# A change to a kernel

A Trainium2 kernel in Tile. Each change is traced through the code before it is run; then its result is given, and at the end why.

## The kernel

This version passes the check below. Parts that the changes do not touch are left out, as marked.

~~~python
from contextlib import ExitStack
import concourse.bass as bass
import concourse.tile as tile
from concourse import mybir
from concourse.bass import ds, ts
from concourse.masks import make_identity
from concourse._compat import with_exitstack
F32 = mybir.dt.float32
I32 = mybir.dt.int32
AF = mybir.ActivationFunctionType
ALU = mybir.AluOpType
AX = mybir.AxisListType
# ... lines 13 to 27 left out
):
    nc = tc.nc
    B, C, T = x.shape
    KC = C // P
# ... lines 32 to 34 left out
    small = ctx.enter_context(tc.tile_pool(name="small", bufs=3))
# ... lines 36 to 43 left out
    def matmul(*args, **kw):
        tc.keep_in_program_order(nc.tensor.matmul(*args, **kw))
    def transpose(*args):
        tc.keep_in_program_order(nc.tensor.transpose(*args))
# ... lines 48 to 55 left out
    products = {n: dram.tile([C, C], F32, name=f"product_{n}") for n in "mz"}
    weights = {"q": w[0], "k": w[1], "v": w[2], "p": w[3], **products}
    class GroupNorm:
# ... lines 59 to 62 left out
        def half_stats(self, c, half, xh):
            if self.st[c] is None:
                self.st[c] = small.tile([P, 2, 6], F32, tag="bnst", bufs=8, name=f"bnst_{self.uid}_{c}")
            stats = nc.vector.bn_stats(self.st[c][:, half, :], xh)
            if self.pinned:
                tc.keep_in_program_order(stats)
# ... lines 69 to 77 left out
        def group_mean(self, ps):
            mean, var = self.mv[:, :, 0], self.mv[:, :, 1]
            self.over_group(ps, mean)
# ... lines 81 to 83 left out
            nc.vector.tensor_sub(d, mean, self.gmean)
# ... lines 85 to 88 left out
        def affine(self, ps):
# ... lines 90 to 100 left out
        def apply(self, engine, dst, src, c):
            s, b = self.s[:, c : c + 1], self.b[:, c : c + 1]
            if engine is nc.scalar:
                tc.keep_in_program_order(nc.scalar.activation(dst, src, AF.Identity, bias=b, scale=s))
            else:
                engine.tensor_scalar(dst, src, s, b, ALU.mult, ALU.add)
    def left_sums(lo, hi, s124, add, sub):
# ... lines 108 to 110 left out
        steps = [lambda j=j: add(s1[j], a21[j], a22[j]) for j in range(n)]
        steps += [lambda j=j: sub(s2[j], s1[j], a11[j]) for j in range(n)]
        steps += [lambda j=j: sub(a21[j], a11[j], a21[j]) for j in range(n)]
        steps += [lambda j=j: sub(s4[j], a12[j], s2[j]) for j in range(n)]
        return {1: a11, 2: a12, 3: s4, 4: a22, 5: s1, 6: s2, 7: a21}, steps
    def right_sums(lo, hi, t124, sub):
# ... lines 117 to 119 left out
        steps = [lambda j=j: sub(t1[j], b12[j], b11[j]) for j in range(n)]
        steps += [lambda j=j: sub(t2[j], b22[j], t1[j]) for j in range(n)]
        steps += [lambda j=j: sub(b12[j], b22[j], b12[j]) for j in range(n)]
        steps += [lambda j=j: sub(t4[j], b21[j], t2[j]) for j in range(n)]
        return {1: b11, 2: b21, 3: b22, 4: t4, 5: t1, 6: t2, 7: b12}, steps
    def main_path(ctx):
        big = ctx.enter_context(tc.tile_pool(name="big", bufs=NBIG))
        wpool = ctx.enter_context(tc.tile_pool(name="wpool", bufs=3))
        upool = ctx.enter_context(tc.tile_pool(name="upool", bufs=1))
        rpool = ctx.enter_context(tc.tile_pool(name="rpool", bufs=2))
# ... lines 130 to 140 left out
        def acc_tile(name):
            return ps_acc.tile([P, HT], F32, tag="acc", name=name)
# ... lines 143 to 155 left out
            return t
        background = []
        def run_background(n):
            for _ in range(min(n, len(background))):
                background.pop(0)()
        def all_background():
            run_background(len(background))
        tail = []
        def finish():
            while tail:
                tail.pop(0)()
        def wino(uid, mm, done, middle=(6, 2, 5, 7), hooks=(), after=(), back=2, early=None):
            hooks = list(hooks)
            ps, t1, u2, u3 = {}, {}, {}, {}
            bank = {1: "a", 2: "a", 6: "b", 7: "b", 4: "b", 5: "c", 3: "c"}
            def u_tile(what, i):
                return upool.tile([P, HT], F32, tag=f"{what}{i}", bufs=2 if what == "t" else 1, name=f"{what}{i}_{uid}")
            def upper(t, i, what):
                t[i] = u_tile(what, i)
                nc.vector.tensor_add(t[i], ps["b", i], t1[i])
            def step(p):
                n = bank[p]
                for i in range(2):
                    start = (n, i) not in ps
                    if start:
                        ps[n, i] = ps_pools["abc".index(n)].tile([P, HT], F32, tag="ps", name=f"ps{n}{i}_{uid}")
                    mm(p, i, ps[n, i], start)
                    if p == 1:
                        t1[i] = u_tile("t", i)
                        nc.scalar.copy(t1[i], ps["a", i])
                    elif p == 2:
                        done(i, 0, 0, ps["a", i], None)
                    elif p == 6:
                        upper(u2, i, "u")
                    elif p == 7:
                        upper(u3, i, "w")
                        done(i, 1, 1, ps["c", i], u3[i])
                    elif p == 4:
                        if early:
                            early(i, u2[i])
                        done(i, 1, 0, ps["b", i], t1[i])
                    elif p == 3:
                        done(i, 0, 1, ps["c", i], u2[i])
                run_background(back)
                for f in hooks.pop(0) if hooks else ():
                    f()
            step(1)
            finish()
# ... lines 204 to 209 stand in the diff
        def prepare(n):
            t = wpool.tile([P, 7, 2, C // 2], F32, tag="w", name=f"prepare_{n}")
            half = lambda kh, mh: weights[n][ts(kh, C // 2), ts(mh, C // 2)].rearrange("(k p) m -> p k m", p=P)
            f = weight_factors(t)
            for p, kh, mh in ((1, 0, 0), (7, 0, 1), (4, 1, 1), (2, 1, 0)):
                load = nc.sync.dma_start(f[p], half(kh, mh))
                if n == "v":
                    tc.keep_in_program_order(load)
            _, steps = left_sums(
                [(f[1], f[7])], [(f[2], f[4])], (lambda j: f[5], lambda j: f[6], lambda j: f[3]),
                lambda *a: tc.keep_in_program_order(nc.vector.tensor_add(*a)),
                lambda *a: tc.keep_in_program_order(nc.vector.tensor_sub(*a)),
            )
            return t, steps
        def keep(n, t):
            return nc.sync.dma_start(wdram[n], t)
        wdram2 = {n: dram.tile([P, 7, 7, P], F32, name=f"sums2_{n}") for n in "qkmvpz"}
        def second_sums(n, t, engine, pin=lambda ins: ins, inside=True):
            quarter = lambda k, i: t[:, :, k, ts(i, P)]
            a11, a21, a12, a22 = quarter(0, 0), quarter(0, 1), quarter(1, 0), quarter(1, 1)
            if inside:
                s3 = a21
                s1, s2, s4 = (big_tile(f"prepare2_{n}_{i}", (P, 7, P)) for i in range(3))
            else:
                u = wpool.tile([P, 4, 7, P], F32, tag="w", name=f"prepare2_{n}")
                s1, s2, s3, s4 = (u[:, i, :, :] for i in range(4))
            f2 = (a11, a12, s4, a22, s1, s2, s3)
            def store():
                for j, f in enumerate(f2):
                    pin(nc.sync.dma_start(wdram2[n][:, :, j, :], f))
            return lambda p, j: f2[j - 1][:, ORDER.index(p), :], [
                *(
                    lambda dst=dst, x=x, y=y, op=op: tc.keep_in_program_order(engine.tensor_tensor(dst, x, y, op))
                    for dst, x, y, op in (
                        (s1, a21, a22, ALU.add), (s2, s1, a11, ALU.subtract), (s3, a11, a21, ALU.subtract),
                        (s4, a12, s2, ALU.subtract),
                    )
                ),
                store,
            ]
        def keep2(n, t):
            for f in second_sums(n, t, nc.gpsimd, inside=False)[1]:
                f()
        twice = {n: [(n, 0), (n, 1)] for n in wdram2}
# ... lines 254 to 266 stand in the diff
                    i = n[1]
                    t = t[:, : 4 - i]
                    pin(nc.sync.dma_start(t, wdram2[n[0]][:, 4 * i : 4 + 3 * i]))
                else:
                    t = t.rearrange("p (i k m) -> p i k m", i=7, k=2)
                    pin(nc.sync.dma_start(t, wdram[n]))
                loaded.append((n, t))
        def weight_part(n):
            name, t = loaded.pop(0)
            assert name == n
            return t
        def weight(n):
            return weight_factors(weight_part(n))
        def image_factors(h, uid, sub=nc.vector.tensor_sub):
            tiles = [pair_tile(f"t{i}_{uid}") for i in (1, 2, 4)]
            halves = lambda t: (t[:, :HT], t[:, HT:])
            return right_sums(
                [halves(t) for t in h[:2]], [halves(t) for t in h[2:]],
                [lambda j, t=t: t[:, j, :] for t in tiles], sub,
            )
        def by_channel(wf, hf, uid, done, **kw):
            def mm(p, i, ps, start):
# ... lines 289 to 294 stand in the diff
                dst = out[oc][:, ts(c, HT)]
                if u is None:
                    nc.scalar.activation(dst, ps, AF.Identity, bias=bias[:, oc : oc + 1])
                else:
                    nc.vector.scalar_tensor_tensor(dst, ps, bias[:, oc : oc + 1], u, ALU.add, ALU.add)
            return done
        def channel_tiles(name):
            return [big_tile(f"{name}_{c}") for c in range(KC)]
        def conv(wf, hf, bias, name, **kw):
            out = channel_tiles(name)
            by_channel(wf, hf, name, biased(out, bias), **kw)
            return out
        def inner_factors(hf, uid, pin=lambda ins: ins, engine=nc.gpsimd):
            f, steps = {}, []
            for p in ORDER:
                t = big_tile(f"inner{p}_{uid}", (P, 4, 2 * P))
                t1, t2, t3, t4 = (t[:, i, :] for i in range(4))
                b11, b12, b21, b22 = (hf[p][k][:, ts(i, 2 * P)] for k in range(2) for i in range(2))
                f[p] = {1: b11, 2: b21, 3: b22, 4: t4, 5: t1, 6: t2, 7: t3}
                def make(engine=engine, ops=((t1, b12, b11), (t2, b22, t1), (t3, b22, b12), (t4, b21, t2))):
                    for dst, x, y in ops:
                        pin(engine.tensor_tensor(dst, x, y, ALU.subtract))
                steps.append(make)
            return f, steps
        def query_factors(f, uid):
            t = big_tile(f"inner_{uid}", (P, 4, 2 * P))
            s1, s2, s3, s4 = (t[:, i, :] for i in range(4))
            a11, a21, a12, a22 = (f[k][:, ts(i, 2 * P)] for k in range(2) for i in range(2))
            for dst, x, y, op in (
                (s1, a21, a22, ALU.add), (s2, s1, a11, ALU.subtract), (s3, a11, a21, ALU.subtract),
                (s4, a12, s2, ALU.subtract),
            ):
                tc.keep_in_program_order(nc.gpsimd.tensor_tensor(dst, x, y, op))
            return {1: a11, 2: a12, 3: s4, 4: a22, 5: s1, 6: s2, 7: s3}
        def inner_steps(uid, parity, k, mm, add, y, x, extra, after7, final, early=(), defer=None, flush=None, between=(), order=None):
            ps, tmp = {}, {}
            def bank(n):
                ps[n] = ps_pools["abc".index(n)].tile([P, 2, 2 * P], F32, tag="ps", name=f"ps{n}_{uid}")[:, :k, :]
            def keep_tmp(what, tag):
                tmp[what] = upool.tile([P, 2, 2 * P], F32, tag=f"{tag}{parity}", name=f"{what}_{uid}")[:, :k, :]
                return tmp[what]
            def put(dst, n, at):
                if x is None:
                    (d,) = dst
                    nc.scalar.copy(d, ps[n])
                else:
                    add(dst, ps[n], x(*at))
            def step(j):
                if j == 1:
                    bank("a")
                    mm(ps["a"], 1, True)
                    bank("b")
                    nc.scalar.copy(ps["b"], ps["a"])
                elif j == 6:
                    mm(ps["b"], 6, False)
                    put([keep_tmp("u2", "u")], "b", (0, 1))
                    while flush:
                        flush.pop(0)()
# ... lines 353 to 357 left out
                elif j == 5:
                    bank("c")
# ... lines 360 to 370 left out
                elif j == 4:
                    mm(ps["b"], 4, False)
                    if defer is None:
                        put(y(1, 0), "b", (1, 0))
                    else:
                        add(y(1, 0), ps["b"], x(1, 0), (0,))
                        defer.append(lambda: add(y(1, 0), ps["b"], x(1, 0), (1,)))
                    extra(1, 0, True, True)
                run_background(1)
            def run():
                if order is None:
                    step(1)
                    finish()
                    steps = [6, 5, *between, 2, 7] if between else [6, 2, 5, 7]
                else:
                    three, four, *rest = tail
                    tail.clear()
                    steps = [{-3: three, -4: four}.get(j, j) for j in order] + rest
                for g in early:
                    g()
                for j in steps:
# ... lines 392 to 394 left out
                tail.extend([lambda: step(3), lambda: step(4)])
                tail.extend(final)
            return step, run
        def conv2(n, f, bias, name, hooks=(), after=(), by_tokens=False, alone=False, own=None):
            out = channel_tiles(name)
            hooks = list(hooks)
# ... lines 401 to 407 left out
            def add(dst, ps, x, parts=None):
                n = max(len(dst), len(x))
                pin = (lambda ins: ins) if parts is None or 0 in parts else tc.keep_in_program_order
                for i in range(n) if parts is None else parts:
# ... lines 412 to 417 left out
                    else:
                        pin(nc.vector.tensor_add(d, psi, xi))
# ... lines 420 to 422 left out
            def biased_half(i, c):
                if bias is not None:
                    for r in range(2):
                        oc = 2 * i + r
                        t = out[oc][:, ts(c, HT)]
                        tc.keep_in_program_order(nc.scalar.activation(t, t, AF.Identity, bias=bias[:, oc : oc + 1]))
            def pair(s, products, y, x, final, **kw):
                def written(r, cc):
                    to = blocks(y, r, cc)
                    if s < 3 or bias is None:
# ... lines 433 to 438 left out
                def mm(ps, j, start):
                    for i, p in enumerate(products):
                        wt = weight_of(i, j)
                        if not by_tokens:
                            matmul(ps[:, i, :], wt, f[p][j], start=start and i == 0, stop=True, skip_group_check=True)
                            continue
                        for h in range(2):
                            matmul(
                                ps[:, i, ts(h, P)], f[p][j][:, ts(h, P)], wt,
# ... lines 448 to 455 left out
                return inner_steps(
                    f"{name}_{s}", s % 2, len(products), mm, add, written, x and (lambda *at: blocks(x, *at)),
                    extra, hooks[s] if s < len(hooks) else (), final, (), **kw,
                )
            second = []
            load = [] if own else [load_weight]
            weights2 = [] if own else [weight_part((n, 0))]
            pair(0, (1, 5), [(1, 0), (1, 1)], None, [])[1]()
            pair(
                1, (2, 6), [(0, 0), (0, 1)], [(1, 0), (1, 0)], [*load, lambda: biased_half(0, 0)], defer=second,
            )[1]()
            if not own:
                weights2.append(weight_part((n, 1)))
            ahead, end = pair(
                3, (3, 4), [(0, 1), (1, 0)], [(0, 1), (1, 0)], [*load, *after],
# ... lines 471 to 477 left out
        def reciprocals(totals, uid, across, direct=None):
            n = len(totals)
            sums = acc_tile(f"sums_{uid}")[:, : n * 2 * P].rearrange("p (t a b) -> p t a b", t=n, a=2)
            for t in range(n):
                for i in range(4):
                    matmul(
                        sums[ts(i, 32), t, :, :], ones, totals[t][:, :, ts(i, P)],
# ... lines 485 to 488 left out
            line = rpool.tile([P, 2, 2, P], F32, tag="line", bufs=1, name=f"line_{uid}")[:, :n]
            queue = direct or nc.sync
            lines = lambda d: d.rearrange("t j i n -> i (t j) n"), line[0:P:32].rearrange("p t a b -> p (t a) b")
            if direct:
                nc.vector.reciprocal(line, sums)
                queue.dma_start(lines[0](rows), lines[1])
            else:
                nc.vector.tensor_copy(line, sums)
# ... lines 497 to 515 left out
        def attention0(b, q, k, v, a, extra, store=None):
            n = 0
            scaled, totals, behind = [], [], []
            for hp in range(KC):
                for tb in (0, 1) if hp < KC - 1 or store else (1, 0):
# ... lines 521 to 523 left out
                    for s in range(NS):
# ... lines 525 to 532 left out
                        nc.scalar.activation(e, sc, AF.Exp, scale=(C // 8) ** -0.5)
# ... lines 534 to 537 left out
                        es.append(e)
                    for f in extra.pop(0) if extra else ():
# ... lines 540 to 547 left out
                    after = extra.pop(0) if extra else []
# ... lines 549 to 555 left out
                    nc.scalar.copy(dst, av)
                    totals.append(total)
# ... lines 558 to 563 left out
                    direct = store is None and (hp, tb) == (KC - 1, 0)
                    engine = nc.gpsimd if hp == KC - 1 and not direct else nc.vector
                    scaled = []
                    def scale(hp=hp, dst=dst, totals=totals, uid=uid, direct=direct, engine=engine, scaled=scaled):
                        r = reciprocals(totals, uid, False, nc.scalar if direct else None)
                        scaled.append(lambda: tc.keep_in_program_order(engine.tensor_tensor(dst, dst, r, ALU.mult)))
                        if store:
                            scaled.append(lambda: store(hp))
                    totals = []
                    if store and hp == KC - 1:
                        behind.append(scale)
# ... lines 575 to 578 left out
        def scores1(f, gf, gsteps, first, uid, stats):
            scale = C**-0.5
# ... lines 581 to 589 left out
            def more(dst, x, y, r, cc):
                tc.keep_in_program_order(
# ... lines 592 to 596 left out
            def add_up(r, c):
                engine = nc.gpsimd if r == c else nc.vector
                on = lambda *a: lambda: tc.keep_in_program_order(engine.tensor_tensor(*a, ALU.add))
# ... lines 600 to 603 left out
            def product(s, p, y, x, before, small, after7=(), final=()):
                def mm(ps, j, start):
                    for i in range(2):
                        matmul(
                            ps[:, i, :], f[p][j][:, ts(i, P)], g2[p][j], start=start and i == 0, stop=True, skip_group_check=True
                        )
                def extra(r, cc, read, written):
                    if p == 6 and written:
                        more((0, 1), (1, 0), (1, 1), r, cc)
                    if p == 7 and written:
                        more((1, 1), (1, 0), (1, 1), r, cc)
                _, run = inner_steps(
                    f"{uid}_{s}", s % 2, 2, mm, add, lambda *at: blocks(y, *at), x and (lambda *at: blocks(x, *at)),
                    extra, after7, final, [lambda: background.extend(small), *(lambda q=q: factors(q) for q in before)],
                )
                run()
            product(0, 1, (1, 0), None, [2], stats[:3] + gsteps[:2])
            product(1, 2, (0, 0), (1, 0), [5], gsteps[2:4], (), [lambda: exps(0, 0)])
            product(2, 5, (1, 1), None, [6, 4], gsteps[4:] + stats[3:5])
            product(3, 6, (1, 0), (1, 0), [7, 3], [])
            product(4, 7, (1, 0), (1, 0), [], stats[5:7])
            product(5, 3, (0, 1), (0, 1), [], stats[7:10] + add_up(0, 0), [lambda: exps(1, 1)], [lambda: exps(0, 1)])
            product(
# ... lines 627 to 631 left out
            on = lambda *a: lambda: tc.keep_in_program_order(nc.gpsimd.tensor_tensor(*a))
            steps = [
# ... lines 634 to 639 left out
            return total, {p: [x[:, i, :] for x in fs[p] for i in range(2)] for p in fs}, steps
        def values1(b, zf, ef, r, xt, uid, hooks):
            last = b == B - 1
            def mm(p, i, ps, start):
                cut = 2 if last and (p, i) == (3, 1) else 1
                for part in range(cut):
                    cols = ts(part, HT // cut)
                    for k in range(4):
                        matmul(
                            ps[:, cols], zf[p][i][:, ts(k, P)], ef[p][k][:, cols],
                            start=start and k == 0, stop=k == 3, skip_group_check=True,
                        )
            def added(xh, o, oc, pin=lambda ins: ins):
                pin(nc.vector.scalar_tensor_tensor(xh, o, obias[1][:, oc : oc + 1], xh, ALU.add, ALU.add))
            def early(i, u):
                xh = xt[i][:, ts(1, HT)]
                nc.vector.tensor_mul(u, u, r[:, 1, :])
                added(xh, u, i)
            def done(i, row, c, ps, u):
                oc = 2 * row + i
                xh = xt[oc][:, ts(c, HT)]
                dst = out[b, oc * P : (oc + 1) * P, ts(c, HT)]
                if last and (row, c) == (0, 1):
                    cut = 2 if i == 1 else 1
                    for part in range(cut):
                        cols = ts(part, HT // cut)
                        nc.vector.tensor_mul(ps[:, cols], ps[:, cols], r[:, c, cols])
                        nc.vector.tensor_add(xh[:, cols], ps[:, cols], xh[:, cols])
                        nc.sync.dma_start(dst[:, cols], xh[:, cols])
                    return
                o = acc_tile(f"o_{uid}_{oc}_{c}") if (row, c) == (1, 1) else ps
                if u is not None:
                    nc.vector.tensor_add(o, ps, u)
                pin = tc.keep_in_program_order if (row, c) == (0, 0) else lambda ins: ins
                pin(nc.vector.tensor_mul(o, o, r[:, c, :]))
                added(xh, o, oc, pin)
                nc.sync.dma_start(dst, xh)
            wino(f"av_{uid}", mm, done, middle=(2, 5, 6, 7), hooks=hooks, back=4, early=early if last else None)
        def norm_hooks(norm, uid):
            return [
                [], [all_background], [lambda: norm.group_mean(acc_tile(f"gmean_{uid}")[:, :KC])],
                [lambda: norm.affine(acc_tile(f"gvar_{uid}")[:, :KC])],
            ]
        def by_head(v):
            return lambda s, head: v[head // 2][:, s * P + head % 2 * 64 : s * P + head % 2 * 64 + 64]
        def raw(n, i):
            ts_ = [pair_tile(f"raw{n}_{h}") for h in range(2)]
            for kc in range(KC):
                nc.sync.dma_start(ts_[kc // 2][:, kc % 2, :], w[i, ts(kc, P), :])
            return [ts_[kc // 2][:, kc % 2, :] for kc in range(KC)]
        def ps_tile(n, name):
            return acc_tile(name) if n == "acc" else ps_pools["abc".index(n)].tile([P, HT], F32, tag="ps", name=name)
        def spread(f, n):
# ... lines 693 to 721 stand in the diff
            for kc in range(KC):
                for i, (m, vec) in enumerate(lhs):
                    matmul(ps[32 * i : 32 * i + 1, :], pcol(vec, kc), m[kc], start=(kc == 0), stop=(kc == KC - 1))
            row = big_tile("bias_rows")
            rows = dram.tile([n, C], F32, name="bias_rows_dram")
            for i in range(n):
                nc.vector.tensor_copy(row[32 * i : 32 * i + 1, :C], ps[32 * i : 32 * i + 1, :])
            nc.sync.dma_start(rows, row[0 : 32 * n : 32, :C])
            cols = const.tile([P, n, KC], F32, name="bias_cols")
            for i in range(n):
                nc.sync.dma_start(cols[:, i, :], rows[i].rearrange("(c p) -> p c", p=P))
            return [cols[:, i, :] for i in range(n)]
        def prologue():
            ident.append(rpool.tile([P, 2, 2, P], F32, tag="line", bufs=1, name="ident")[:, 0, 0, :])
            make_identity(nc, ident[0])
            raw_k = raw("k", 5)
            raw_q = raw("q", 4)
            h0 = [load_x(0, c, "h0") for c in range(KC)]
            first = {n: prepare(n) for n in "qk"}
# ... lines 741 to 747 stand in the diff
            hf, steps = image_factors(h0, "h0_0")
            def normed():
                norm.affine(acc_tile("gvar_0_0")[:, :KC])
                for c in range(KC):
                    norm.apply(nc.scalar if c % 2 else nc.gpsimd, h0[c], h0[c], c)
            product(
                wq, wk, "m", {6: lambda: norm.group_mean(acc_tile("gmean_0_0")[:, :KC]), 8: normed},
            )
            for f in first["q"][1]:
                f()
            inner, ih = inner_factors(hf, "h0_0", tc.keep_in_program_order)
            background.extend([*steps, *first["k"][1], ih[6], *ih[:6]])
            q = conv(weight_factors(first["q"][0]), hf, pcols("bq0"), "q0_0", middle=(2, 5, 6, 7), back=4)
            finish()
            all_background()
            wv = natural(raw_v, "v", ("a", "acc"))
            wk2, k_sums = second_sums("k", first["k"][0], nc.vector)
            for f in k_sums[:4]:
                f()
            bias = bias_products([(wk, "bq1"), (raw_p, "bv1"), (raw_p0, "bv0")])
            norm1, x1, made = GroupNorm(0, "0_1", halves=True), [load_x(1, c, "x1") for c in range(KC)], {}
            for f in (k_sums[4], *first["v"][1]):
# ... lines 770 to 776 stand in the diff
                for f in made[n][1]:
                    f()
            wv2, v_sums = second_sums("v", first["v"][0], nc.gpsimd)
            _, q_sums = second_sums("q", first["q"][0], nc.gpsimd)
            k = conv2(
                "k", inner, None, "k0_0",
                [v_sums, [*q_sums, lambda: ready("m")], [], [lambda: sum_up("m")]], own=wk2,
            )
            m_sums = second_sums("m", made["m"][0], nc.gpsimd)[1]
            v = conv2(
# ... lines 787 to 803 stand in the diff
                ],
            }
            return by_head(v), q, k, norm1, later
        psum_pools("first", 2)
        v, q, k, norm0, later = prologue()
        spills = {}
        def load_again(b, c, what):
            t = big_tile(f"{what}_{b}_{c}")
            nc.sync.dma_start(t, spills[b][c])
            return t
        def begun(load, norm, b, what):
            t = [None] * KC
            def start(c):
                t[c] = load(b, c, what)
            return (
                t, [lambda c=c: start(c) for c in range(KC)],
                [lambda c=c: norm.apply(nc.scalar, t[c], t[c], c) for c in range(KC)],
            )
        here = lambda *t: tc.keep_in_program_order(nc.vector.tensor_sub(*t))
        def factors_ahead(h, loads, applies, uid):
            made, hooks = {}, [[] for _ in range(5)]
            def begin():
                for f in loads:
                    f()
                hf, t = image_factors(h, uid, here)
                made["inner"], inner = inner_factors(hf, uid)
                hooks[1] += applies[:1]
                hooks[2] += [applies[1], inner[0], *t[:2]]
                hooks[3] += [*applies[2:], inner[1], *t[2:]]
                hooks[4] += [*inner[2:4], lambda: background.extend(inner[4:])]
            hooks[0].append(begin)
            return hooks, made
        def projection(b, af, xt, hooks=()):
            norm = GroupNorm(1, f"1_{b}", pinned=b > 0)
            stats, rest = [], []
            def residual(i, r, c, ps, u):
                oc = 2 * r + i
                xh = xt[oc][:, ts(c, HT)]
                tc.keep_in_program_order(
                    nc.vector.scalar_tensor_tensor(xh, ps, obias[0][:, oc : oc + 1], xh, ALU.add, ALU.add)
                )
                if (r, c) == (1, 1):
                    rest.append(lambda: tc.keep_in_program_order(nc.vector.tensor_add(xh, xh, u)))
                elif u is not None:
                    nc.vector.tensor_add(xh, xh, u)
                stats.append(lambda: norm.half_stats(oc, c, xh))
                if c == 1 - r:
                    stats.append(lambda: norm.end_stats(oc))
            def add_rest():
# ... lines 853 to 858 left out
            by_channel(
                weight("p"), af, f"p_{b}", residual, middle=(5, 6, 7, 2), hooks=[[], [], hooks, [], [add_rest]],
                after=[load_weight, store],
            )
            return norm, stats
        def projection2(b, inner, hooks):
            norm = GroupNorm(1, f"1_{b}", halves=True)
            y = conv2("p", inner, obias[0], f"p_{b}", hooks, alone=True)
# ... lines 867 to 875 left out
            _, _, (mean,), (affine,) = norm_hooks(norm, f"1_{b}")
            return xt, {
                0: [lambda c=c: residual(c) for c in range(KC)], 1: stats[:2], 3: [*stats[2:], store], 4: [mean],
                5: [affine], 7: applies[:2], 9: applies[2:],
            }
        def values(b, f, hooks=()):
            norm = None
            if b + 1 < B:
                norm = GroupNorm(0, f"0_{b + 1}", pinned=b == 1)
                if b == 1:
                    xs = []
                    hooks = [*hooks, *([[]] * (4 - len(hooks)))]
                    hooks[0] = [*hooks[0], lambda: xs.extend(load_x(2, c, "ahead") for c in range(KC))]
                    for i in range(2):
                        hooks[i + 2] = [*hooks[i + 2], *(lambda c=c: norm.stats(c, xs[c]) for c in (2 * i, 2 * i + 1))]
                else:
                    for c in range(KC):
                        background.append(lambda c=c: norm.stats(c, load_x(b + 1, c, "ahead")))
            v = conv2("v", f, None, f"v0_{b}", hooks, by_tokens=True)
            return by_head(v), norm
        def keys_and_queries(b, f, norm, loads, factors, q_hooks):
            mean, affine = [], []
            if norm:
                mean.append(lambda: norm.group_mean(acc_tile(f"gmean_0_{b + 1}")[:, :KC]))
                affine.append(lambda: norm.affine(acc_tile(f"gvar_0_{b + 1}")[:, :KC]))
            k = conv2("k", f, None, f"k0_{b}", [[all_background, *mean], loads, affine, factors])
            q = conv2("q", f, pcols("bq0"), f"q0_{b}", q_hooks)
            return q, k
        def layer1_scores(b, inner, hooks=()):
            g = conv2("m", inner, ubias, f"g1_{b}", hooks)
            stiles = [pair_tile(f"sg{i}_{b}") for i in (1, 2, 4)]
            halves = lambda t: (t[:, :HT], t[:, HT:])
            gf, gsteps = left_sums(
                [halves(t) for t in g[:2]], [halves(t) for t in g[2:]], [lambda j, t=t: t[:, j, :] for t in stiles],
                lambda *a: tc.keep_in_program_order(nc.vector.tensor_add(*a)),
                lambda *a: tc.keep_in_program_order(nc.vector.tensor_sub(*a)),
            )
            return gf, gsteps
        def layer1_rest(b, inner, gf, gsteps, stats, hooks, ahead):
            first = query_factors(gf[1], f"1_1_{b}")
            total, ef, esteps = scores1(inner, gf, gsteps, first, f"1_{b}", stats)
            state = {}
            def sums():
                state["r"] = reciprocals([total], f"1_{b}", True, nc.sync)
            z = conv2(
                "z", inner, None, f"z1_{b}", [hooks[0], [*hooks[1], *esteps[:2]], [*hooks[2], sums], [*hooks[3], *esteps[2:]]],
                after=[lambda: [f() for f in zsteps[:4]], lambda: background.extend(zsteps[4:])], by_tokens=True,
            )
            all_background()
            xt = [load_again(b, c, "x") for c in range(KC)]
            stiles = [pair_tile(f"sz{i}_{b}") for i in (1, 2, 4)]
            halves = lambda i, h: (z[i][:, ts(h, HT)], z[2 + i][:, ts(h, HT)])
            zf, zsteps = left_sums(
                [halves(i, 0) for i in range(2)], [halves(i, 1) for i in range(2)],
                [lambda j, t=t: t[:, j, :] for t in stiles],
                lambda *a: tc.keep_in_program_order(nc.vector.tensor_add(*a)),
                lambda *a: tc.keep_in_program_order(nc.vector.tensor_sub(*a)),
            )
            values1(b, zf, ef, state["r"], xt, f"1_{b}", ahead)
# ... lines 935 to 940 stand in the diff
            last = b + 1 == B
            if b > 0:
                h, uid = x1, f"h1_{b - 1}"
            else:
                h, loads, applies = begun(load_x, norm0, 1, "h0")
                uid = "h0_1"
                for f in loads:
                    f()
                plan = {2 * c + 3: [f] for c, f in enumerate(applies)}
            for i, fs in plan.items():
                extra[i] += fs
            a = channel_tiles(f"a0_{b}")
            hf, t = image_factors(h, uid, here)
            inner, ih = inner_factors(hf, uid, tc.keep_in_program_order)
            V = nc.vector
            af, steps = image_factors(a, f"a_{b}", here)
            if last:
                plan = {9: t[:2], 11: t[2:4], 13: [*t[4:6], *steps[:2]], 15: [*t[6:], *steps[2:4]]}
            else:
                plan = {
                    9: [*t[:2], lambda: ih[0](V)], 11: [*t[2:4], lambda: ih[1](V), lambda: ih[3](V)],
                    13: [lambda: ih[2](V)], 15: t[4:],
                }
            for i, fs in plan.items():
                extra[i] += fs
            psum_pools(f"attention_{b}", 1)
            if last:
                scaled, _ = attention0(b, q, k, v, a, extra)
                for f in steps[4:7]:
                    f()
                psum_pools(f"products_{b}", 2)
                xt = [load_x(b, c, "x") for c in range(KC)]
                for f in ih:
                    f()
                norm1, stats = projection(b, af, xt, [*scaled, steps[7]])
                gf, gsteps = layer1_scores(b - 1, inner)
                _, _, mean, affine = norm_hooks(norm1, f"1_{b}")
                h, loads, applies = begun(load_again, norm1, b, "h1")
                ahead = [loads, *([f] for f in applies)]
                layer1_rest(b - 1, inner, gf, gsteps, stats, [mean, affine, [], []], ahead)
                break
            kept = apool.tile([KC, P, T], F32, tag="kept", name=f"kept_{b}")
            scaled, behind = attention0(b, q, k, v, a, extra, lambda hp: nc.sync.dma_start(kept[hp], a[hp]))
            for f in ih[4:]:
                f()
            psum_pools(f"products_{b}", 2)
            tail.extend(behind)
            if b > 0:
                gf, gsteps = layer1_scores(b - 1, inner)
                h, loads, applies = begun(load_x, norm0, b + 1, "h0")
                ahead, made = factors_ahead(h, loads, applies, f"h0_{b + 1}")
                ahead[0][:0], ahead[3][:0] = scaled[:1], scaled[1:]
# ... lines 993 to 1002 left out
            def factors_of_a():
                af, t = image_factors(again, f"a_{b}")
                f, ia = inner_factors(af, f"a_{b}", tc.keep_in_program_order)
# ... lines 1006 to 1017 left out
        hf, steps = image_factors(h, f"h1_{B - 1}")
        inner, sums2 = inner_factors(hf, f"h1_{B - 1}")
        for f in steps + sums2:
# ... lines 1021 to 1036 left out
        ps = acc_tile("ps_good")
        matmul(ps[0:1, 0:1], both, ones[:, 0:1], start=True, stop=True)
        nc.vector.tensor_scalar(flag, ps[0:1, 0:1], -1.0, float(P), ALU.mult, ALU.add)
    def general_path(b, ctx):
# ... lines 1041 to 1045 left out
        wpool = ctx.enter_context(tc.tile_pool(name="gw", bufs=2))
        ident = qkpool.tile([P, P], F32, tag="ident", name="g_ident")
        make_identity(nc, ident)
        def weight(n):
            t = wpool.tile([P, KC, C], F32, tag="w", name=f"g_w_{n}")
            nc.sync.dma_start(t, weights[n].rearrange("(kc p) o -> p kc o", p=P))
            return t
        def acc_tile(name):
            return ps_acc.tile([P, HT], F32, tag="acc", name=name)
        def normed(layer, xt):
# ... lines 1056 to 1059 left out
            norm.affine(acc_tile(f"g_gvar_{layer}")[:, :KC])
# ... lines 1061 to 1064 left out
        def by_channel(wt, h, biases, name):
            t = [qkpool.tile([P, T], F32, tag=f"{name}{oc}", name=f"g_{name}_{oc}") for oc in range(KC)]
            for oc in range(KC):
                for th in range(2):
                    ps = acc_tile(f"g_ps_{name}_{oc}_{th}")
                    for kc in range(KC):
                        nc.tensor.matmul(
                            ps, wt[:, kc, ts(oc, P)], h[kc][:, ts(th, HT)], start=(kc == 0), stop=(kc == KC - 1)
# ... lines 1073 to 1075 left out
        def by_token(wt, h, name):
            t = qkpool.tile([P, NS, C], F32, tag="v", name=f"g_{name}")
            for s in range(NS):
                ps = acc_tile(f"g_ps_{name}_{s}")
                for kc in range(KC):
                    nc.tensor.matmul(ps, h[kc][:, ts(s, P)], wt[:, kc, :], start=(kc == 0), stop=(kc == KC - 1))
                nc.vector.tensor_copy(t[:, s, :], ps)
            return t
        def softmax_transposed(score, scale, uid):
# ... lines 1085 to 1098 left out
            for g in range(NS // 4):
                pt = acc_tile(f"g_tr_{uid}_{g}")
                for j in range(4):
                    nc.tensor.transpose(pt[:, ts(j, P)], e[:, ts(4 * g + j, P)], ident)
                nc.vector.tensor_copy(eT[:, ts(g, 4), :], pt.rearrange("p (a b) -> p a b", a=4))
# ... lines 1104 to 1112 left out
        for hp in range(KC):
            for t in range(NS):
                ps = acc_tile(f"g_av0_{hp}_{t}")
                for j in range(2):
# ... lines 1117 to 1119 left out
                    eT = softmax_transposed(score, (C // 8) ** -0.5, f"0_{hp}_{t}_{j}")
# ... lines 1121 to 1139 left out
        for t in range(NS):
# ... lines 1141 to 1145 left out
            eT = softmax_transposed(score, C**-0.5, f"1_{t}")
# ... lines 1147 to 1163 left out
def kernel(**inputs):
# ... lines 1165 to 1168 left out
    B, C, H, W = x.shape
    NH, KC = 8, C // P
    w0 = np.asarray(inputs["L0_conv_w_qkv"]).reshape(NH, 3, C // NH, C).transpose(1, 3, 0, 2).reshape(3, C, C)
    b0 = np.asarray(inputs["L0_conv_b_qkv"]).reshape(NH, 3, C // NH).transpose(1, 0, 2).reshape(3, C)
# ... lines 1173 to 1181 left out
    for i, n in enumerate((C // 32, C // 8)):
        for g in range(P // n):
            gmat[i, g * n : (g + 1) * n, g * n : (g + 1) * n] = 1.0 / n
    arrays = {
        "in_x": np.ascontiguousarray(x.reshape(B, C, H * W)),
# ... lines 1187 to 1191 left out
    args = [nc.dram_tensor(n, a.shape, mybir.dt.from_np(a.dtype), kind="ExternalInput").ap() for n, a in arrays.items()]
    args.append(nc.dram_tensor("out", (B, C, H * W), F32, kind="ExternalOutput").ap())
# ... lines 1194 to 1196 left out
    return np.asarray(r.results[0]["out"]).reshape(B, C, H, W)
~~~

## The check

Each version is built for the chip and then run in the instruction-level simulator with its race detector on. The run must end, and the outputs must be finite and agree with the reference within bounds. A version can fail by a data race, a semaphore race, a deadlock, NaN or inf, wrong values, a read of memory that it has not written, or a refusal by the build. The simulator fills memory that was never written with NaN and refuses most reads of bytes that still belong to an earlier tile. Tile gives a tile its slot at its first write; tiles of one tag take their slots in the order in which the code first writes them, while other ready work may be reordered; a deadlock over slots is found when the kernel is built.

## Change 1, to the kernel above

~~~diff
--- before.py
+++ after.py
@@ -204,6 +204,7 @@
             for p in middle:
                 step(p)
             tail.extend([lambda: step(4), lambda: step(3), *after])
+        pin = tc.keep_in_program_order
         wdram = {n: dram.tile([P, 7, 2, C // 2], F32, name=f"sums_{n}") for n in weights}
         def weight_factors(t):
             return {p: t[:, ORDER.index(p), :, :] for p in range(1, 8)}
@@ -254,13 +255,14 @@
         layer0 = [*twice["v"], *twice["k"], *twice["q"]]
         uses = [*layer0, *twice["p"]]
         for b in range(1, B - 1):
-            uses += [*twice["m"], *twice["z"], *layer0, *twice["p"]]
+            m0, m1 = twice["m"]
+            uses += [m0, *([None] * 2 * (b == 1)), m1, *twice["z"], *layer0, *twice["p"]]
         uses += ["p", *twice["m"], *twice["z"]]
         uses += [*twice["m"], *twice["z"]]
         loaded = []
         def load_weight(pin=lambda ins: ins):
-            if uses:
-                n = uses.pop(0)
+            n = uses.pop(0) if uses else None
+            if n is not None:
                 t = wpool.tile([P, 7 * C], F32, tag="w", name=f"w_{n[0]}_{len(uses)}")
                 if isinstance(n, tuple):
                     t = t.rearrange("p (i j m) -> p i j m", i=4, j=7)
@@ -289,6 +291,11 @@
                 for k in range(2):
                     matmul(ps, wf[p][:, k, ts(i, P)], hf[p][k], start=start and k == 0, stop=k == 1, skip_group_check=True)
             wino(uid, mm, done, **kw)
+        def z_factors():
+            t, steps = prepare("z")
+            sums = second_sums("z", t, nc.gpsimd, pin, False)[1]
+            load = lambda: load_weight(pin)
+            return {3: steps, 5: sums[:1], 7: sums[1:2], 9: sums[2:3], 11: sums[3:4], 12: [sums[4], load, load]}
         def biased(out, bias):
             def done(i, r, c, ps, u):
                 oc = 2 * r + i
@@ -693,29 +700,34 @@
             for i in range(n):
                 f(i, nc.scalar.copy if i % 2 else nc.vector.tensor_copy)
         ident = []
-        def natural(wt, nm, banks):
+        def natural(wt, nm, banks, cut=1):
             ts_ = [pair_tile(f"nat{nm}_{h}") for h in range(2)]
             t = [ts_[o // 2][:, o % 2, :] for o in range(KC)]
             pt = [ps_tile(banks[o // 2], f"tr_w{nm}_{o}") for o in range(KC)]
             for kc in range(KC):
                 for o in range(KC):
                     transpose(pt[o][:, ts(kc, P)], wt[kc][:, ts(o, P)], ident[0])
-            spread(lambda o, copy: tc.keep_in_program_order(copy(t[o], pt[o])), KC)
+            for h in range(cut):
+                spread(lambda o, copy: tc.keep_in_program_order(copy(t[o][:, ts(h, C // cut)], pt[o][:, ts(h, C // cut)])), KC)
             return t
-        def product(lhs, rhs, nm, hooks=(), bank="a"):
+        def product(lhs, rhs, nm, hooks=(), banks="aaaa", defer=False):
             hooks = dict(hooks)
             ts_ = [pair_tile(f"prod{nm}_{h}") for h in range(2)]
-            for ic in range(KC):
-                ps = ps_tile(bank, f"ps_w{nm}_{ic}")
+            def part(ic):
+                ps = ps_tile(banks[ic], f"ps_w{nm}_{ic}")
                 for kc in range(KC):
                     matmul(ps, lhs[kc][:, ts(ic, P)], rhs[kc], start=(kc == 0), stop=(kc == KC - 1))
                     if ic * KC + kc in hooks:
                         hooks[ic * KC + kc]()
-                (nc.vector.tensor_copy if nm == "z" and ic == KC - 1 else nc.scalar.copy)(ts_[ic // 2][:, ic % 2, :], ps)
+                nc.scalar.copy(ts_[ic // 2][:, ic % 2, :], ps)
                 if ic % 2:
                     nc.sync.dma_start(
                         products[nm][ts(ic // 2, C // 2), :].rearrange("(kc p) o -> p kc o", p=P), ts_[ic // 2]
                     )
+            for ic in range(KC - defer):
+                part(ic)
+            if defer:
+                tail.append(lambda: part(KC - 1))
         def bias_products(lhs):
             n = len(lhs)
             ps = ps_tile("c", "ps_bias")
@@ -741,7 +753,7 @@
             raw_v, raw_p0, raw_p = raw("v", 6), raw("p0", 3), raw("p", 7)
             first["v"] = prepare("v")
             wk = natural(raw_k, "k", ("a", "b"))
-            wq = natural(raw_q, "q", ("c", "acc"))
+            wq = natural(raw_q, "q", ("c", "acc"), 2)
             norm = GroupNorm(0, "0_0", pinned=True)
             for c in range(KC):
                 norm.stats(c, h0[c])
@@ -770,7 +782,7 @@
                 f()
             for c in range(KC):
                 norm1.stats(c, x1[c])
-            product(wv, raw_p, "z", bank="b")
+            product(wv, raw_p, "z", banks="bbbc", defer=True)
             def ready(n):
                 made[n] = prepare(n)
             def sum_up(n):
@@ -787,17 +799,13 @@
                 "v", inner, None, "v0_0", [m_sums, [], [], []], by_tokens=True, own=wv2,
             )
             p0, p0_steps = prepare("p")
-            t, steps = prepare("z")
-            pin = tc.keep_in_program_order
             load = lambda: load_weight(pin)
-            _, p_sums = second_sums("p", p0, nc.gpsimd, pin, False)
-            _, z_sums = second_sums("z", t, nc.gpsimd, pin, False)
+            p_sums = second_sums("p", p0, nc.gpsimd, pin, False)[1]
             _, _, mean, affine = norm_hooks(norm1, "0_1")
             later = {
-                0: [*mean, *p0_steps], 1: [*affine, p_sums[0]], 2: [p_sums[1]], 3: [p_sums[2], *steps],
-                4: [*p_sums[3:], lambda: pin(keep("p", p0))], 5: z_sums[:1], 6: [load], 7: z_sums[1:2], 9: z_sums[2:3],
-                11: z_sums[3:4], 12: [
-                    z_sums[4], load, load,
+                0: mean, 1: affine, 3: [*p0_steps, lambda: pin(keep("p", p0))], 4: [load], 5: p_sums[:1], 7: p_sums[1:2],
+                9: p_sums[2:3], 11: p_sums[3:4], 12: [
+                    p_sums[4], load, load,
                     lambda: pin(nc.vector.tensor_copy(ubias, bias[0])),
                     lambda: pin(nc.vector.tensor_add(obias[1], bias[1], pcols("bp1"))),
                     lambda: pin(nc.vector.tensor_add(obias[0], bias[2], pcols("bp0"))),
@@ -935,6 +943,8 @@
         x1, plan = None, {}
         for b in range(B):
             extra = [[] for _ in range(2 * 2 * KC)]
+            if b == 1:
+                later = z_factors()
             for i, fs in later.items():
                 extra[i] += fs
             later = {}
~~~

### Trace

1. The hunks, in order.
- H1: `pin = tc.keep_in_program_order` moves up to `main_path` scope.
- H2: `uses` gains two `None` entries between `m0` and `m1` for b == 1; `load_weight` skips a `None`. Touches tag "w" (bufs=3) and the DRAM tiles `wdram2`.
- H3: new `z_factors()`, which does `prepare("z")`, the second sums and two loads. Tag "w", `products["z"]`, `wdram2["z"]`.
- H4: `natural` gains `cut`; `product` gains per-part `banks` and `defer`; the last z evacuation moves from VectorE to ScalarE. PSUM pools a, b, c, acc, and `tail`.
- H5: `wq` is copied out in two column halves.
- H6: product z uses banks "bbbc", with part 3 deferred.
- H7: the z preparation leaves the prologue; `later` is retimed for p.
- H8: `later = z_factors()` at b == 1.

2. H1, H5. Every use of `pin` lies inside `main_path` after the assignment; functions with a `pin` parameter shadow it. With cut=2 and C=512, h=0 copies columns 0:256 and h=1 copies 256:512 of each of the four `pt[o]`, so all of `t[o]` is written. `spread` picks the engine by `i % 2`, so one bank keeps one reader engine in both halves. fp32 PSUM reads on ScalarE and VectorE are legal.

3. H4, product m. The default `banks="aaaa"` gives `banks[ic]` = "a" for ic 0..3, and `range(KC - False)` is 4 trips. The hook keys 6 and 8 still equal `ic * KC + kc`. The emitted sequence is unchanged.

4. H6, when part(3) of z runs. Parts 0, 1, 2 are emitted at once on pool b, and part(3) goes on `tail`, which was emptied by the `finish()` after the q conv. The next drain is in conv2("k"): `pair(0, ...)[1]()` calls `run()`, whose `order is None` branch does `step(1)` and then `finish()`. Step 1 takes one tile of a and one of b. part(3) then takes a tile of c, before `bank("c")` at j == 5. Is a c slot free? The earlier c holder `ps_bias` was copied into `row` inside `bias_products`. part(3) releases its tile after the ScalarE copy, which depends only on its own four matmuls, so j == 5 gets a slot with `psum_pools("first", 2)`. Its group starts with `start=(kc == 0)` in its own bank, so no open group in a or b loses its bits.

5. Longer lifetimes. `wv`, `raw_p` and `prodz_1` now live one step into conv2("k"). Could a big slot cycle form? conv2's `out` tiles take slots at first write, which comes after part(3). NBIG and `pair_tile` are left out, so the headroom cannot be summed.

6. Who writes `products["z"]` before it is read? Rows 0:256 are stored at ic=1 and rows 256:512 at ic=3, inside conv2("k") of the prologue. The only printed main-path reader, `prepare("z")`, is now traced at b == 1, after both stores. The `ready("m")` hook reads `products["m"]`, which is not deferred.

7. The load count for b = 0. The list begins v0, v1, k0, k1, q0, q1, p0, p1. The old `later` held three loads (6, 12, 12), and the new one holds three (4, 12, 12). They fetch v0, v1, k0, whose `wdram2` tiles were stored in the prologue. Each conv2 without `own` consumes two parts and calls `load_weight` twice, so three stay ahead until the `None` entries.

8. Slots in attention 0, new order of first writes on tag "w". `p0` takes slot A in the prologue; v0 at hook 4 takes B; `u_p` (`prepare2_p`) takes C at hook 5. `p0_steps` and `keep("p")` sit at hook 3 and the sums at 5, 7, 9, 11, so A is free after hook 11. At hook 12 the `store` reads `u_p` and also `a11`, `a12`, `a22` of `p0`, which corrects the last sentence: A and C are both free only after `p_sums[4]`. That store is listed ahead of `load, load`, so v1 and k0 take A and C. The peak is 3 live tiles. In `left_sums` the data order also holds: `p0_steps` at hook 3 precede the GpSimd sums that read all seven factors.

9. The load stream after b = 0. B is not printed; `b == 1`, `load_x(2, ...)` and `range(1, B - 1)` fit B = 4, and B ≥ 3 is needed for the `None` entries. With three ahead: conv v consumes v0, v1 and loads k1, q0; conv k loads q1, p0; conv q loads p1, m0; conv p consumes p0, p1 and makes two calls. In the old list these fetched m1, z0. In the new list they pop `None, None`. So attention 1 begins with `loaded` = [m0], one slot held. That iteration's tail (lines 993 to 1017) is left out; the order v, k, q, p is taken from `uses`.

10. Attention 1. `z_factors()` is traced at the loop top: `prepare("z")` writes t into a second slot, after p0 or p1 is released by conv p's matmuls. Steps 3 and 4 of conv p's last pair may still sit on `tail`, together with `*load`. If so, p1 is still held at trace time: live tiles are m0, p1 and t, which is 3, since p0 was consumed by earlier pairs. `u_z` is first written at hook 5 and needs p1's slot, so the tail must drain before that. The pending `load` pops a `None` in either case, provided it runs before hook 12. Where the tail drains at the change of PSUM pools is left out (`psum_pools`, lines 143 to 155); those steps write tiles of the old pools, so they are likely emitted before the pools switch, ahead of hook 5.

11. Hook 12 of attention 1. `sums[4]` stores seven pieces into `wdram2["z"]`, then two loads pop m1 and z0. `loaded` = [m0, m1, z0], as in the old version at this point. z0 reads `wdram2["z"][:, 0:4]` just after the store. The Trainium skill, page DMA: Bandwidth & Descriptors, says one queue does not order a read after a write; here `wdram2["z"]` is a pool tile, so Tile places the wait from the tracked access. m1 and z0 need the slots of t and `u_z`, freed by the store that is pinned ahead of them on the sync queue.

12. Neighbours on the engines. `steps` (4 VectorE ops) at hook 3 wait on the loads of t. The GpSimd sums at 5 to 11 need `u_z`'s slot and `steps`. `extra` has 16 entries, and the keys reach 12. The `weight_part` asserts see m0, m1, z0, z1 in order in `layer1_scores` and `layer1_rest`. `wdram["z"]` had no writer before and has no entry in `uses`. The first conv2("z") runs in iteration b = 1 after attention, so `wdram2["z"]` is written by then.

13. Weighing. No printed line leads to a race, an unwritten read or a wrong index. The load counts balance: two calls skipped, two added. The open risk is a slot deadlock at build on tag "w" in attention 1, where m0, t and `u_z` fill all three slots. The riskiest new access is the z0 load right after the z store, closed by the order `12: [sums[4], load, load]` and the tracked DRAM tile. The version is expected to pass.

Verdict before the run: it passes the check (chance of passing: 80 in 100).

### Result

The version passed the check.

## Why change 1 passed

A near version deadlocked:

~~~text
DeadlockException: Deadlock detected!
Tile prepare2_p_868 (needed by I-1177, InstTensorTensor from kernel.py::243) is waiting for a slot of tag 'w' of pool 'wpool' (bufs=3); all of that tag's slots are held by prepare_p_863, prepare_z_869, w_v_90_1156.
If the tiles on a line above must be live at the same time, raise bufs= for their tag or give some of them another tag.
  line 1202, in kernel: with tile.TileContext(nc) as tc:
~~~

From that version to this one:

~~~diff
--- before.py
+++ after.py
@@ -944,7 +944,9 @@
         for b in range(B):
             extra = [[] for _ in range(2 * 2 * KC)]
+            if b == 1:
+                later = z_factors()
             for i, fs in later.items():
                 extra[i] += fs
-            later = z_factors() if b == 0 else {}
+            later = {}
             last = b + 1 == B
             if b > 0:
~~~

The tight place is tag "w" of `wpool`, `bufs=3`. The rule comes from the check's statement and the message: a tile takes its slot at its first write, and tiles of one tag are first written in code order. `prepare(n)` issues its four `dma_start` loads when it is called, so the place of the `z_factors()` call fixes when `prepare_z` takes a slot.

Attention 0 already needs all three slots: `prepare_p`, the v0 load at hook 4, and `prepare2_p` at hook 5. `if b == 1: later = z_factors()` keeps `prepare_z` out of that window.

The near version had `later = z_factors() if b == 0 else {}`, which runs before `attention0` of b = 0. The order became `prepare_p`, `prepare_z`, v0, `prepare2_p`. The message shows this: prepare2_p_868 waits for a slot held by prepare_p_863, prepare_z_869 and w_v_90_1156. I-1177 is likely `p_sums[0]`, its first write.

None of the three can be released. `prepare_p` is read by the sums that write `prepare2_p`. `prepare_z` is read by hooks of attention 1, and v0 by the conv after attention 0. There the last matmuls on v0, `step(3)` and `step(4)` of the second pair, go on `tail` and are likely emitted after a matmul on v1 (the order of the later pairs is left out), and the v1 load is pinned behind `p_sums[4]`. Tile found this while building, so no program existed. The passing version on a chip: not run.

The trace in hindsight. Step 8 decided it: `p0`, v0 and `prepare2_p` fill the three "w" slots in attention 0, with `prepare_z` absent until b == 1 (step 10).

Step 9 guessed "fit B = 4". The name w_v_90_1156 gives 91 entries in `uses`; 8 + 2 + 5 + 4 + 12·(B − 2) = 91 yields B = 8. The load counts hold for either value.

Step 13 placed the slot risk only in attention 1; the near version broke in attention 0.

Steps 5, 9 and 10 rested on left-out lines (NBIG, the iteration's tail, `psum_pools`). The clean build settles those slot doubts.

To carry over. When a change moves a helper that both issues loads at call time and returns deferred steps, place its tile's first write at the call, not at the hooks. Then list the live tiles of that tag against `bufs` from the call to the tile's last reader.
